# A change to a kernel

A Trainium2 kernel in raw Bass. Each change is traced through the code before it is run; then its result is given, and at the end why.

## The inputs

From the reference program:

~~~python
kernel_name = 'mk_xattn_ffn_d2_seqx_r8_1f18a5'
~~~

The reference program's inputs, by name, type and shape:

~~~text
x: float32 [8, 128, 128]
ctx_768: float32 [8, 128, 96]
L0_xattn_Wq: float32 [128, 128]
L0_xattn_bq: float32 [128]
L0_xattn_Wkv: float32 [256, 96]
L0_xattn_bkv: float32 [256]
L0_xattn_Wo: float32 [128, 128]
L0_xattn_bo: float32 [128]
L0_ffn_router_w: float32 [8, 128]
L0_ffn_expert_fc: float32 [8, 128, 512]
L0_ffn_expert_proj: float32 [8, 128, 512]
L1_xattn_Wq: float32 [128, 128]
L1_xattn_bq: float32 [128]
L1_xattn_Wk: float32 [96, 128]
L1_xattn_bk: float32 [128]
L1_xattn_Wv: float32 [96, 128]
L1_xattn_bv: float32 [128]
L1_xattn_Wo: float32 [128, 128]
L1_xattn_bo: float32 [128]
L1_ffn_Wg: float32 [128, 8]
L1_ffn_bg: float32 [8]
L1_ffn_W1: float32 [8, 128, 256]
L1_ffn_b1: float32 [8, 256]
L1_ffn_W2: float32 [8, 256, 128]
L1_ffn_b2: float32 [8, 128]
~~~

## The kernel

This version passes the check below. Parts that the changes do not touch are left out, as marked.

~~~python
import concourse.bass as bass
from concourse import mybir
from contextlib import ExitStack
import math
B, L, D = 8, 128, 128
M, DC = 128, 96
H, DH = 16, 8
E = 8
F0, F1 = 4 * D, 2 * D
N = B * L
P = 128
C0, C1 = F0 // P, F1 // P
HB = B // 2
HT = (N // 2 + E * (P - 1)) // P
TILES = 2 * HT
XS_PARTS = [(0, 2), (2, 6), (6, HT)]
# ... lines 17 to 23 stand in the diff
PTR = 8
TRR = 4
FLOOR = 2.0 ** -96
FLOOR_SHIFT = -CLAMP + 96 * math.log(2.0) / SCALE
GATE_EPS = 1e-9
LN_EPS = 1e-5
A_COLS = dict(wk=512, wv=128, bk=4, bv=1, bq=4, wq=512)
R_COLS = dict(wo0=128, bo0=128, rw=8, wk=512, wv=128, wq=512, bq=4, bk=4, bv=1, wo1=128, bo1=128,
              wg=8, bg=8)
A_FIRST = 512 + 128 + 4 + 1
def columns(sizes):
    at, out = 0, {}
    for name, n in sizes.items():
        out[name] = (at, at + n)
        at += n
    return out, at
A_AT, A_N = columns(A_COLS)
R_AT, R_N = columns(R_COLS)
def build(nc, x_in, ctx_in, wa_in, wr_in, fc_in, proj_in, w1_in, w2_in, b2_in, out):
# ... lines 43 to 48 left out
    with ctx:
        def sb(name, shape, dt=fp32):
            return ctx.enter_context(nc.sbuf_tensor(name, shape, dt))
        def sem(name):
            return ctx.enter_context(nc.semaphore(name))
        ident = sb("ident", [P, P])
        ones_bf = sb("ones_bf", [P, P], bf16)
        ones = sb("ones", [P, P])
        before = sb("before", [P, P], bf16)
# ... lines 58 to 69 left out
        w1 = fc[:].rearrange("p e f -> p (e f)")[:, 0:E * (F1 + C1)].rearrange("p (e f) -> p e f", e=E)
        w2 = proj[:].rearrange("p e c d -> p (e c d)")[:, 0:E * C1 * D].rearrange("p (e c d) -> p e c d", e=E, c=C1)
        b2 = sb("b2", [E, D])
        def wcol(layer, name):
            if layer == 0 and name in A_AT:
                lo, hi = A_AT[name]
                return wa[:, lo:hi]
            lo, hi = R_AT[name + str(layer) if name in ("wo", "bo") else name]
            return wr[:, lo:hi]
        xr = sb("xr", [P, B, D])
        xn = sb("xn", [P, B, D])
        xT = sb("xT", [P, N])
        q4 = sb("q4", [P, 4, N])
        k4 = sb("k4", [P, 4, N])
        vaug = sb("vaug", [P, B, H, 32])
        work = sb("work", [P, 4096])
        work2 = sb("work2", [P, 2048])
        mx = sb("mx", [P, B, H])
        mT = sb("mT", [H, TRR, L])
        PT = sb("PT", [P, PTR, 512])
        osb = sb("osb", [P, 2, 256])
        rc = sb("rc", [P, 2, H])
        att = sb("att", [P, 2, D])
        OT = sb("OT", [P, B, L])
# ... lines 94 to 97 left out
        qk_sums = sb("qk_sums", [P, 16])
# ... lines 99 to 127 left out
        p2 = sb("p2", [P, B, E])
        m1 = sb("m1", [P, B])
        m2 = sb("m2", [P, B])
        gsum = sb("gsum", [P, B])
        gates = sb("gates", [P, B, E])
        gT = sb("gT", [E, B, L])
        hT = work2[:].rearrange("p (h c n) -> p h c n", h=2, c=C1)
# ... lines 135 to 141 stand in the diff
        dve_chain, act_chain, pool_chain = sem("dve_chain"), sem("act_chain"), sem("pool_chain")
        ln_var, ln_rstd, ln_norm, ln_tr, ln_xT = (sem(n) for n in ("ln_var", "ln_rstd", "ln_norm", "ln_tr", "ln_xT"))
        bo_added = sem("bo_added")
# ... lines 145 to 151 stand in the diff
            sem(n) for n in ("o_ps", "o_sb", "t_ps", "att_sb", "a_ps", "ot_sb", "y_ps"))
        lg_ps, oh_rdy, cum_ps, slot_rdy, eid_rdy = (
            sem(n) for n in ("lg_ps", "oh_rdy", "cum_ps", "slot_rdy", "eid_rdy"))
        xsT_ps, xsT_sb, fc_rdy, h_ps, h_relu, h_sq, yt_ps, yt_sb = (
            sem(n) for n in ("xsT_ps", "xsT_sb", "fc_rdy", "h_ps", "h_relu", "h_sq", "yt_ps", "yt_sb"))
        lg1_ps, lg1_sub, lg1_exp, gates_rdy, gT_ps, gT_sb, b2_ps, b2_added = (
            sem(n) for n in ("lg1_ps", "lg1_sub", "lg1_exp", "gates_rdy", "gT_ps", "gT_sb", "b2_ps", "b2_added"))
        up_ps, hT_rdy, dn_ps, x_exp = (sem(n) for n in ("up_ps", "hT_rdy", "dn_ps", "x_exp"))
        s_out = sem("s_out")
        xs_in = [[sem(f"xs_in{h}_{i}") for i in range(len(XS_PARTS))] for h in range(2)]
        b_done = sem("b_done")
        y_out = [sem(f"y_out{i}") for i in range(YR)]
        moe_added = sem("moe_added")
        gathered = [sem(f"gathered{b}") for b in range(B)]
        CONSTS = 6
# ... lines 167 to 175 stand in the diff
        UP_BANK = ((3, 4), (5, 0))
        DN_BANK = (1, 2)
        ROUTE = 0
        H_BANK, XT_BANK, Y_BANK = (3, 4), 5, 1
        RING = [{}, {}]
        for layer in range(2):
            for n in range(STEPS):
                m = n - LAG
                if layer == 1 and n == 8:
                    for i in range(4, 8):
# ... lines 186 to 192 stand in the diff
                    RING[1]["guard"] = len(RING[1])
        ring_at = lambda layer, what: 3 + RING[layer][what] % 3
        ring_no = lambda layer, what: len(RING[0]) * layer + RING[layer][what] + 1
        XT_NO = lambda k, half: 2 * k + half + 1 - (k == 3)
        block = ctx.enter_context(nc.Block())
        @block.sync
        def _(sp):
            sp.dma_start(ctxT[:], ctx_in).then_inc(s_ctx, 16)
            sp.dma_start(wa[:, 0:A_FIRST], wa_in[:, 0:A_FIRST]).then_inc(s_wa, 16)
            sp.dma_start(wa[:, A_FIRST:A_N], wa_in[:, A_FIRST:A_N]).then_inc(s_wq, 16)
            sp.dma_start(wr[:], wr_in).then_inc(s_wr, 16)
            sp.dma_start(proj[:], proj_in).then_inc(s_fc, 16)
            sp.dma_start(b2[:], b2_in).then_inc(s_b2, 16)
            sp.wait_ge(pool_const, CONSTS)
            for h in range(2):
                sp.dma_start(slots_x[h].rearrange("(t p) d -> p t d", p=P),
                             zeros[:].unsqueeze(1).to_broadcast([P, HT, D])).then_inc(s_zero, 16)
# ... lines 210 to 217 stand in the diff
                sp.dma_start(xs[:, lo:hi, :],
                             slots_x[0].rearrange("(t p) d -> p t d", p=P)[:, lo:hi, :]).then_inc(xs_in[0][i], 16)
            for t in range(TILES):
                sp.wait_ge(yt_sb, t + 1)
# ... lines 222 to 230 stand in the diff
                             xr[:, 4 * half:4 * half + 4, :]).then_inc(s_out, 16)
            sp.wait_ge(s_out, 32)
        @block.gpsimd
        def _(pool):
            count = [0]
            def link(ins):
                count[0] += 1
# ... lines 238 to 240 left out
            nc.gpsimd.affine_select(out=ident[:], in_=ones[:], pattern=[[-1, P]], compare_op=ALU.is_equal,
# ... lines 242 to 258 left out
            def add_bo(layer, half):
# ... lines 260 to 262 left out
                nc.gpsimd.tensor_tensor(xr[:, sl, :], xr[:, sl, :],
                                        wcol(layer, "bo").unsqueeze(1).to_broadcast([P, 4, D]),
# ... lines 265 to 293 left out
                ins = nc.gpsimd.tensor_tensor(xr[:, b, :], xr[:, b, :], yg[:, b, :], ALU.add)
            ins.then_inc(moe_added, 1)
            rsqrt(2, 0)
            gather(1)
            rsqrt(2, 1)
            for j in range(4 * B):
                if j == 6:
# ... lines 301 to 307 stand in the diff
            rsqrt(3, 1)
        @block.scalar
        def _(act):
            act.dma_start(xr[:], x_in.rearrange("(b t) d -> t b d", t=L)).then_inc(s_x, 16)
            count = [0]
            def link(ins):
                count[0] += 1
                ins.then_inc(act_chain, 1)
                act.wait_ge(act_chain, count[0])
            def ln_evac(k, half):
                act.wait_ge(ln_tr, 2 * k + half + 1)
                if k == 1 and half == 0:
                    act.wait_ge(q_ps, 8)
                if k == 2:
                    act.wait_ge(lg_ps, half + 1)
                if k == 3 and half == 0:
                    act.wait_ge(q_ps, 16)
                nc.scalar.activation(xT[:, 512 * half:512 * half + 512], ps[:, LN_BANK[k][half], :],
                                     ACT.Copy).then_inc(ln_xT, 1)
            def ln_evac_ring():
                act.wait_ge(ln_tr, 6)
                act.wait_ge(lg_ps, 2)
                nc.scalar.activation(xT[:, 512:1024], ps[:, ring_at(1, "ln"), :], ACT.Copy).then_inc(b_done, 1)
            def keys_evac(layer, i):
                act.wait_ge(k_ps, 8 * layer + i + 1)
                half, k = divmod(i, 4)
                nc.scalar.activation(k4[:, k, 512 * half:512 * half + 512], ps[:, K_BANK[layer][i], :], ACT.Identity,
                                     bias=bk4[:, layer, k:k + 1],
                                     accum_out=qk_sums[:, i:i + 1] if layer else None).then_inc(k_sb, 1)
            def values_evac(half):
                act.wait_ge(v_ps, 2 + half + 1)
                src = ps[:, V_BANK[1][half], :].rearrange("p (q g x) -> p q g x", g=4, x=16)
                dst = vaug[:].rearrange("p b (c j g) x -> p (b c) j g x", c=2, j=2)
                for j in range(2):
                    ins = nc.scalar.activation(dst[:, 8 * half:8 * half + 8, j, :, 8 * j:8 * j + 8],
                                               src[:, :, :, 8 * j:8 * j + 8], ACT.Copy)
                ins.then_inc(v_sb, 1)
            def queries_evac(layer, i):
                act.wait_ge(q_ps, 8 * layer + i + 1)
                half, k = divmod(i, 4)
# ... lines 348 to 358 stand in the diff
            def attention(layer):
                def exp(j):
                    act.wait_ge(st_ps, SB(layer, j))
                    if SB(layer, j) > PTR:
                        act.wait_ge(o_ps, SB(layer, j) - PTR)
                    nc.scalar.activation(PT[:, j % PTR, :], ps[:, ring_at(layer, ("st", j)), :], ACT.Exp,
                                         scale=SCALE).then_inc(b_done, 1)
                def top_evac(b):
# ... lines 367 to 373 stand in the diff
                        act.wait_ge(t_ps, layer * B + b - 1)
                    nc.scalar.activation(osb[:, b % 2, :], ps[:, 6, 0:256], ACT.Copy).then_inc(o_sb, 1)
                for n in range(STEPS):
# ... lines 377 to 383 stand in the diff
                        top_evac(n // 2 - 1)
                    if 0 <= m < 2 * B:
                        exp(2 * m + 1)
                    if layer == 0 and n < 2:
                        keys_evac(0, 4 + 2 * n)
# ... lines 389 to 397 stand in the diff
                        guard_evac()
# ... lines 399 to 418 stand in the diff
                sl = slice(4 * half, 4 * half + 4)
                nc.scalar.activation(pr[:, sl, :], lg[:, sl, :], ACT.Exp, scale=1.0 / TEMP).then_inc(lg1_exp, 1)
            act.wait_ge(s_wa, 16)
            act.wait_ge(dve_const, 1)
            for i in range(4):
                keys_evac(0, i)
            ln_evac(0, 0)
            for i in range(4):
                queries_evac(0, i)
            attention(0)
            def fc_copy(t):
# ... lines 430 to 432 left out
                nc.scalar.activation(fcb[:, t % 2, :], fc[:, bass.ds(expert, 1), :].rearrange("p a f -> p (a f)"),
                                     ACT.Copy).then_inc(fc_rdy, 1)
# ... lines 435 to 439 left out
            for t in range(TILES):
# ... lines 441 to 450 left out
                if t == 21:
                    queries_evac(1, 0)
                    queries_evac(1, 1)
            queries_evac(1, 2)
            queries_evac(1, 3)
            attention(1)
            def gates_evac(half):
# ... lines 458 to 466 stand in the diff
                        act.wait_ge(dn_ps, idx - 1)
                    nc.scalar.activation(hT[:, idx % 2, c, :], ps[:, UP_BANK[idx % 2][c], :], ACT.Gelu,
                                         bias=w1[:, e, F1 + c:F1 + c + 1]).then_inc(hT_rdy, 1)
                if idx == 3:
# ... lines 471 to 478 stand in the diff
            count = [0]
            def link(ins):
                count[0] += 1
                ins.then_inc(dve_chain, 1)
                dve.wait_ge(dve_chain, count[0])
            def ln_stats(k, half):
                bs = range(4 * half, 4 * half + 4)
# ... lines 486 to 503 left out
            def v_evac(half):
                dve.wait_ge(v_ps, half + 1)
                src = ps[:, V_BANK[0][half], :].rearrange("p (q g x) -> p q g x", g=4, x=16)
# ... lines 507 to 510 left out
                ins.then_inc(v_sb, 1)
            def attention(layer):
                def tops(j):
                    dve.wait_ge(s_ps, SB(layer, j))
                    b, g = divmod(j, 4)
                    nc.vector.tensor_reduce(mx[:, b, 4 * g:4 * g + 4], ps[:, j % 3, :].rearrange("p (k m) -> p k m", m=M),
                                            axis=AX, op=ALU.max).then_inc(s_top, 1)
                def clip_tops(b):
                    dve.wait_ge(s_top, SB(layer, 4 * b + 3))
                    link(nc.vector.tensor_scalar(mx[:, b, :], mx[:, b, :], -CLAMP, CLAMP, ALU.max, ALU.min))
                    nc.vector.tensor_scalar(mx[:, b, :], mx[:, b, :], FLOOR_SHIFT, None, ALU.max).then_inc(top_clip, 1)
                def norm(b):
                    dve.wait_ge(t_ps, BB(layer, b))
                    t = ps[:, 7, 0:256].rearrange("p (q x) -> p q x", x=32)
                    link(nc.vector.reciprocal(rc[:, b % 2, :].rearrange("p (q j) -> p q j", j=2), t[:, :, 16:18]))
                    if layer * B + b >= 2:
                        dve.wait_ge(a_ps, layer * B + b - 1)
                    nc.vector.tensor_tensor(
                        att[:, b % 2, :].rearrange("p (q j d) -> p q j d", j=2, d=DH),
                        t[:, :, 0:16].rearrange("p q (j d) -> p q j d", d=DH),
                        rc[:, b % 2, :].rearrange("p (q j) -> p q j", j=2).unsqueeze(3).to_broadcast([P, 8, 2, DH]),
                        ALU.mult).then_inc(att_sb, 1)
                def ot(b):
                    dve.wait_ge(a_ps, BB(layer, b))
                    ins = nc.vector.tensor_scalar(OT[:, b, :], ps[:, 7, 256:384], wcol(layer, "bv"), None, ALU.add)
                    ins.then_inc(ot_sb, 1)
                def guarded(half):
                    dve.wait_ge(ot_sb, BB(1, 4 * half + 3))
                    sl = slice(4 * half, 4 * half + 4)
                    nc.vector.copy_predicated(OT[:, sl, :], nan_any[:, 0:1].unsqueeze(2).to_broadcast([P, 4, L]),
                                              vmean[:, sl].unsqueeze(2).to_broadcast([P, 4, L])).then_inc(ot_guarded, 1)
# ... lines 542 to 548 left out
                for n in range(STEPS):
# ... lines 550 to 556 left out
                        ln_stats(2, 1)
                    if layer == 1 and n == 6:
                        ln_normalise(2, 1)
                    if layer == 1 and n == 9:
                        guard_count()
                    if layer == 1 and n == 11:
                        guard_means()
# ... lines 564 to 588 stand in the diff
                    gate_probs(0)
                    gate_tops(0)
                    gate_values(0)
                ln_normalise(2 * layer + 1, 1)
            def guard_count():
                dve.wait_ge(b_done, ring_no(1, ("q", 7)))
                link(nc.vector.tensor_tensor(tn2[:], qk_sums[:], qk_sums[:], ALU.not_equal))
                nc.vector.tensor_reduce(nan_rows[:], tn2[:], axis=AX, op=ALU.add).then_inc(guard_cnt, 1)
            def guard_means():
                dve.wait_ge(b_done, ring_no(1, "guard"))
                nc.vector.tensor_scalar(vmean[:], gsb[:, 0:B], 1.0 / M, wcol(1, "bv"), ALU.mult, ALU.add).then_inc(nan_known, 1)
# ... lines 600 to 606 left out
            def first_max(src, top, onehot, bs=slice(0, B)):
                n = bs.stop - bs.start
                link(nc.vector.tensor_reduce(top[:, bs], src[:, bs, :], axis=AX, op=ALU.max))
                link(nc.vector.tensor_tensor(eq[:, bs, :], src[:, bs, :], top[:, bs].unsqueeze(2).to_broadcast([P, n, E]), ALU.is_equal))
# ... lines 611 to 613 left out
            def gate_logits(half):
                sl = slice(4 * half, 4 * half + 4)
                dve.wait_ge(lg1_ps, half + 1)
                link(nc.vector.tensor_tensor(lg[:, sl, :], ps[:, LG_BANK[half], 0:32].rearrange("p (b e) -> p b e", e=E),
                                             wcol(1, "bg").unsqueeze(1).to_broadcast([P, 4, E]), ALU.add))
# ... lines 619 to 641 left out
            def choose(h):
                bs = slice(HB * h, HB * h + HB)
                dve.wait_ge(lg_ps, h + 1)
                link(nc.vector.tensor_copy(lg[:, bs, :], ps[:, ROUTE, 0:E * HB].rearrange("p (b e) -> p b e", e=E)))
                first_max(lg, m1, oh, bs).then_inc(oh_rdy, 1)
# ... lines 647 to 678 left out
            link(nc.vector.tensor_reduce(shift_row[:], ident[:, DH:P:32], axis=AX, op=ALU.add))
            dve.wait_ge(s_wa, 16)
            nc.vector.tensor_scalar(bk4[:, 0, :], wcol(0, "bk"), shift_row[:, 0:1], None, ALU.subtract).then_inc(dve_const, 1)
# ... lines 682 to 691 left out
            nc.vector.tensor_scalar(bk4[:, 1, :], wcol(1, "bk"), shift_row[:, 0:1], None, ALU.subtract).then_inc(dve_const, 1)
            attention(0)
            choose(1)
# ... lines 695 to 729 left out
            for idx in range(2 * E):
                half, e = divmod(idx, E)
# ... lines 732 to 755 left out
        def _(pe):
            mm = nc.tensor.matmul
            def k_proj(layer, i):
                half, k = divmod(i, 4)
                mm(ps[:, K_BANK[layer][i], :], wcol(layer, "wk")[0:DC, P * k:P * k + P],
                   ctxT[:, 512 * half:512 * half + 512], start=True, stop=True).then_inc(k_ps, 1)
            def v_proj(layer, half):
                for i in range(4):
                    b = 4 * half + i
                    ins = mm(ps[:, V_BANK[layer][half], 128 * i:128 * i + 128], ctxT[:, M * b:M * b + M],
                             wcol(layer, "wv")[0:DC, :], start=True, stop=True)
                ins.then_inc(v_ps, 1)
            def ln_transpose(k, half):
                pe.wait_ge(ln_norm, 2 * k + half + 1)
                for i in range(4):
                    ins = nc.tensor.transpose(ps[:, LN_BANK[k][half], 128 * i:128 * i + 128], xn[:, 4 * half + i, :], ident[:])
                ins.then_inc(ln_tr, 1)
            def q_proj(layer, i):
                half, k = divmod(i, 4)
                if k == 0:
                    pe.wait_ge(ln_xT, 4 * layer + half + 1)
                mm(ps[:, Q_BANK[layer][i], :], wcol(layer, "wq")[:, P * k:P * k + P], xT[:, 512 * half:512 * half + 512],
                   start=True, stop=True).then_inc(q_ps, 1)
            def second_half(layer, n):
                if layer == 0 and n == 0:
                    pe.wait_ge(ln_xT, 1)
                    k_proj(0, 4)
                    pe.wait_ge(q_sb, 1)
                    k_proj(0, 5)
                if layer == 0 and n == 1:
                    pe.wait_ge(q_sb, 2)
                    k_proj(0, 6)
                    pe.wait_ge(q_sb, 4)
                    k_proj(0, 7)
                if layer == 0 and n == 2:
                    pe.wait_ge(k_sb, 5)
                    ln_transpose(0, 1)
                    pe.wait_ge(k_sb, 6)
# ... lines 794 to 820 stand in the diff
                    pe.wait_ge(ln_norm, 6)
# ... lines 822 to 848 stand in the diff
                        pe.wait_ge(t_row[b % TRR], 16 * ((BB(layer, b) - 1) // TRR + 1))
                    if ring_no(layer, ("st", 2 * m + 1)) > 3:
                        pe.wait_ge(b_done, ring_no(layer, ("st", 2 * m + 1)) - 3)
                def score(n, i, k):
                    b, u = divmod(n, 2)
                    r = 32 * (2 * u + i)
                    ins = mm(ps[:, (2 * n + i) % 3, P * k:P * k + P], q4[r:r + 32, k, L * b:L * b + L],
                             k4[r:r + 32, k, M * b:M * b + M], start=True, stop=True, tile_position=(r, 0))
                    if k == 3:
# ... lines 858 to 864 stand in the diff
                        ins.then_inc(st_ps, 1)
                def top_transpose(b):
                    if layer == 0:
# ... lines 868 to 891 stand in the diff
                        ins = mm(ps[32 * k:32 * k + 32, 6, 128 * c:128 * c + 128], vaug[:, b, 4 * g + k, :],
                                 PT[:, j % PTR, 128 * k:128 * k + 128], start=first, stop=not first,
                                 tile_position=(0, 32 * k))
# ... lines 895 to 904 stand in the diff
                def a_transpose(b):
                    pe.wait_ge(att_sb, BB(layer, b))
                    nc.tensor.transpose(ps[:, 7, 256:384], att[:, b % 2, :], ident[:]).then_inc(a_ps, 1)
                def out_proj(half):
                    pe.wait_ge(s_wr, 16)
                    pe.wait_ge(s_top, SB(layer, 4 * B - 3 + half))
                    if layer == 0 and half == 1:
                        pe.wait_ge(k_sb, 11)
                    if layer == 0:
                        pe.wait_ge(ot_sb, BB(0, 4 * half + 3))
                    else:
                        pe.wait_ge(ot_guarded, half + 1)
                    for i in range(4):
                        ins = mm(ps[:, y_bank(layer, half), 128 * i:128 * i + 128], OT[:, 4 * half + i, :], wcol(layer, "wo"),
                                 start=True, stop=True)
                    ins.then_inc(y_ps, 1)
                for n in range(STEPS):
                    m = n - LAG
# ... lines 923 to 931 left out
                                score(n, i, k)
                        for i in range(2):
                            if 0 <= m < 2 * B:
                                score_t(m, i, k)
                    if layer == 1 and n == 10:
                        pe.wait_ge(b_done, ring_no(1, "guard") - 3)
                        pe.wait_ge(guard_in, 1)
# ... lines 939 to 979 stand in the diff
                pe.wait_ge(ln_xT, XT_NO(3, half))
                for i in range(4):
                    b = 4 * half + i
                    ins = mm(ps[:, LG_BANK[half], E * i:E * i + E], xT[:, L * b:L * b + L], wcol(1, "wg"), start=True, stop=True)
                ins.then_inc(lg1_ps, 1)
# ... lines 985 to 992 stand in the diff
                    mm(ps[:, UP_BANK[idx % 2][c], :], w1[:, e, P * c:P * c + P], xT[:, 512 * half:512 * half + 512],
                       start=True, stop=True).then_inc(up_ps, 1)
            def expert_down(idx):
                e = idx % E
                pe.wait_ge(hT_rdy, C1 * (idx + 1))
                if idx == 0:
                    pe.wait_ge(lg1_sub, 1)
                if idx >= 2:
                    pe.wait_ge(x_exp, idx - 1)
                for i in range(4):
                    for c in range(C1):
                        ins = mm(ps[:, DN_BANK[idx % 2], P * i:P * i + P], hT[:, idx % 2, c, P * i:P * i + P], w2[:, e, c, :],
                                 start=(c == 0), stop=(c == C1 - 1))
                ins.then_inc(dn_ps, 1)
            def gates_transpose(half):
                pe.wait_ge(gates_rdy, half + 1)
                for i in range(4):
                    ins = nc.tensor.transpose(ps[0:E, GT_BANK[half], L * i:L * i + L], gates[:, 4 * half + i, :], ident[:])
                ins.then_inc(gT_ps, 1)
            def gated_b2(half):
                pe.wait_ge(gT_sb, half + 1)
                pe.wait_ge(s_b2, 16)
                for i in range(4):
                    ins = mm(ps[:, GT_BANK[half], D * i:D * i + D], gT[:, 4 * half + i, :], b2[:], start=True, stop=True)
                ins.then_inc(b2_ps, 1)
            def router(h):
                pe.wait_ge(ln_xT, 3 + h)
                if h == 0:
                    pe.wait_ge(k_sb, 9)
                if h == 1:
                    pe.wait_ge(eid_rdy, 1)
                for i in range(HB):
                    b = HB * h + i
                    ins = mm(ps[:, ROUTE, E * i:E * i + E], xT[:, L * b:L * b + L], wcol(0, "rw"), start=True, stop=True)
                ins.then_inc(lg_ps, 1)
            def ranks(h):
                pe.wait_ge(oh_rdy, h + 1)
                mine = oh[:, HB * h:HB * h + HB, :]
                mm(ps[:, ROUTE, 64:96], before[:], mine.rearrange("p b e -> p (b e)"), start=True, stop=False)
                for b in range(HB - 1):
                    mm(ps[:, ROUTE, 64 + E * (b + 1):96].rearrange("p (b e) -> p b e", e=E), ones_bf[:],
                       mine[:, b:b + 1, :].to_broadcast([P, HB - 1 - b, E]), start=False, stop=(b == HB - 2))
                for b in range(HB):
                    ins = mm(ps[:, ROUTE, 96:104], ones_bf[:], mine[:, b, :], start=(b == 0), stop=(b == HB - 1))
# ... lines 1037 to 1044 left out
            for i in range(3):
                q_proj(0, i)
            pe.wait_ge(k_sb, 4)
            q_proj(0, 3)
            attention(0)
            pe.wait_ge(k_sb, 12)
            ln_transpose(1, 1)
            router(1)
            def xs_transpose(t):
# ... lines 1054 to 1058 left out
                nc.tensor.transpose(ps[:, XT_BANK, 0:P], xs[:, t, :], ident[:]).then_inc(xsT_ps, 1)
            def up(t):
# ... lines 1061 to 1064 left out
                for c in range(C0):
                    ins = mm(ps[:, H_BANK[t % 2], P * c:P * c + P], fcb[:, t % 2, P * c:P * c + P], xsT[:, t % 2, :],
                             start=True, stop=True)
                ins.then_inc(h_ps, 1)
            def down(t):
# ... lines 1070 to 1073 left out
                for c in range(C0):
                    ins = mm(ps[:, Y_BANK, 0:D], h2[:, t % 2, P * c:P * c + P],
# ... lines 1076 to 1080 left out
            for t in range(TILES):
# ... lines 1082 to 1092 left out
                if t == 21:
                    q_proj(1, 0)
                    q_proj(1, 1)
            q_proj(1, 2)
            down(TILES - 1)
            q_proj(1, 3)
            pe.wait_ge(yt_sb, TILES)
            attention(1)
            for idx in range(2 * E):
                expert_down(idx)
                if idx + 2 < 2 * E:
                    expert_up(idx + 2)
# ... lines 1105 to 1117 left out
def kernel(**inputs):
# ... lines 1119 to 1121 left out
    def get(name):
        return np.asarray(inputs[name])
# ... lines 1124 to 1138 left out
    kv = get("L0_xattn_Wkv").reshape(H, 2, DH, DC)
    bkv = get("L0_xattn_bkv").reshape(H, 2, DH)
    layer0 = dict(
        wk=spaced(rows(kv[:, 0].reshape(D, DC).T)), wv=rows(kv[:, 1].reshape(D, DC)[vperm].T),
        wq=spaced(get("L0_xattn_Wq").T), bq=bias4(get("L0_xattn_bq")),
        bk=bias4(bkv[:, 0].reshape(D)), bv=bkv[:, 1].reshape(D)[vperm][:, None])
    rest = dict(
        wo0=get("L0_xattn_Wo").T[vperm], bo0=spread(get("L0_xattn_bo")), rw=get("L0_ffn_router_w").T,
        wk=spaced(rows(get("L1_xattn_Wk"))), wv=rows(get("L1_xattn_Wv")[:, vperm]), wq=spaced(get("L1_xattn_Wq")),
        bq=bias4(get("L1_xattn_bq")),
        bk=bias4(get("L1_xattn_bk")), bv=get("L1_xattn_bv")[vperm][:, None],
        wo1=get("L1_xattn_Wo")[vperm], bo1=spread(get("L1_xattn_bo")), wg=get("L1_ffn_Wg"), bg=spread(get("L1_ffn_bg")))
    arrays = dict(
        x=get("x").reshape(N, D),
        ctxT=get("ctx_768").reshape(B * M, DC).T,
        wa=np.concatenate([layer0[n] for n in A_COLS], axis=1),
        wr=np.concatenate([rest[n] for n in R_COLS], axis=1),
        fc=get("L0_ffn_expert_fc").transpose(1, 0, 2),
        proj=get("L0_ffn_expert_proj").reshape(E, D, C0, P).transpose(3, 0, 2, 1),
        w1=np.concatenate([get("L1_ffn_W1"), get("L1_ffn_b1").reshape(E, C1, P).transpose(0, 2, 1)], axis=2).transpose(1, 0, 2),
        w2=get("L1_ffn_W2").reshape(E, C1, P, D).transpose(2, 0, 1, 3),
        b2=get("L1_ffn_b2"))
# ... lines 1161 to 1169 left out
~~~

## The check

Each version is built for the chip and then run in the instruction-level simulator with its race detector on. The run must end, and the outputs must be finite and agree with the reference within bounds. A version can fail by a data race, a semaphore race, a deadlock, NaN or inf, wrong values, a read of memory that it has not written, or a refusal by the build. The simulator fills memory that was never written with NaN and refuses most reads of bytes that still belong to an earlier tile.

## Change 1, to the kernel above

~~~diff
--- before.py
+++ after.py
@@ -17,7 +17,7 @@
 SCALE = float(DH) ** -0.5
 CLAMP = 10000.0 / SCALE
 TEMP = 5.0
-LAG = 5
+LAG = 4
 YR = 4
 VLAG = LAG + 1
 STEPS = 2 * B + LAG + 3
@@ -135,7 +135,7 @@
         ps = ctx.enter_context(nc.psum_tensor("ps", [P, 8, 512], fp32))
         s_x, s_ctx, s_wa, s_wq, s_wr = sem("s_x"), sem("s_ctx"), sem("s_wa"), sem("s_wq"), sem("s_wr")
         s_fc, s_b2, s_zero = sem("s_fc"), sem("s_b2"), sem("s_zero")
-        s_w12 = sem("s_w12")
+        s_w12 = [sem(f"s_w12_{e}") for e in range(E)]
         scattered = [sem(f"scattered{h}") for h in range(2)]
         pool_const = sem("pool_const")
         dve_const = sem("dve_const")
@@ -145,7 +145,7 @@
         k_ps, k_sb, v_ps, v_sb, q_ps, q_sb = (sem(n) for n in ("k_ps", "k_sb", "v_ps", "v_sb", "q_ps", "q_sb"))
         guard_in, guard_cnt, guard_tot, nan_known, ot_guarded = (
             sem(n) for n in ("guard_in", "guard_cnt", "guard_tot", "nan_known", "ot_guarded"))
-        s_ps, s_top, top_clip, m_ps, m_sb = (sem(n) for n in ("s_ps", "s_top", "top_clip", "m_ps", "m_sb"))
+        s_ps, s_top, top_clip, m_ps = (sem(n) for n in ("s_ps", "s_top", "top_clip", "m_ps"))
         t_row = [sem(f"t_row{i}") for i in range(TRR)]
         st_ps, p_clamp = sem("st_ps"), sem("p_clamp")
         o_ps, o_sb, t_ps, att_sb, a_ps, ot_sb, y_ps = (
@@ -167,9 +167,12 @@
         SB = lambda l, j: 4 * B * l + j + 1
         BB = lambda l, b: l * B + b + 1
         y_bank = lambda layer, half: (2, 1 if layer == 0 else 7)[half]
+        Q_STEP = {4: (4,), 5: (5,), 6: (6, 7)}
+        QS = lambda layer, i: 4 * layer + i
+        FLIP = 2 * (1 - LAG % 2)
         K_BANK = [[0, 1, 2, 3, 4, 5, 6, 3], [0, 2, 1, 2, 3, 4, 5, 6]]
-        Q_BANK = [[5, 6, 7, 3, 6, 3, 5, 4], [2, 6, 7, 0]]
-        V_BANK = [[5, 4], [3, 4]]
+        Q_BANK = [[5, 6, 7, 3], [2, 6, 7, 0]]
+        V_BANK = [[5, 6], [4, 5]]
         LN_BANK = [[4, 4], [1, 2], [0, None], [0, 6]]
         LG_BANK = (1, 7)
         GT_BANK = (6, 7)
@@ -186,7 +189,13 @@
                         RING[1]["q", i] = len(RING[1])
                 if 0 <= m < 2 * B:
                     RING[layer]["st", 2 * m] = len(RING[layer])
+                if n % 2 == 0 and 2 <= n <= 2 * B:
+                    RING[layer]["top", n // 2 - 1] = len(RING[layer])
+                if 0 <= m < 2 * B:
                     RING[layer]["st", 2 * m + 1] = len(RING[layer])
+                if layer == 0:
+                    for i in Q_STEP.get(n, ()):
+                        RING[0]["q", i] = len(RING[0])
                 if layer == 1 and n == 7:
                     RING[1]["ln"] = len(RING[1])
                 if layer == 1 and n == 10:
@@ -210,8 +219,13 @@
             sp.dma_start(fc[:], fc_in).then_inc(s_fc, 16)
             def shift_rows(layer):
                 for b in range(B):
-                    sp.wait_ge(m_sb, BB(layer, b))
+                    sp.wait_ge(b_done, ring_no(layer, ("top", b)))
                     sp.dma_start(q4[DH:P:32, :, L * b:L * b + L], mT[:, b % TRR, :]).then_inc(t_row[b % TRR], 16)
+                    if layer == 1 and b >= 1:
+                        expert_weights(b - 1)
+            def expert_weights(e):
+                sp.dma_start(w1[:, e, :], w1_in[:, e, :]).then_inc(s_w12[e], 16)
+                sp.dma_start(w2[:, e], w2_in[:, e]).then_inc(s_w12[e], 16)
             shift_rows(0)
             sp.wait_ge(scattered[0], 16 * HB)
             for i, (lo, hi) in enumerate(XS_PARTS):
@@ -222,9 +236,8 @@
                 sp.dma_start(slots_y[t // HT][t % HT * P:(t % HT + 1) * P, :], ys[:, t % YR, :]).then_inc(y_out[t % YR], 16)
             sp.wait_ge(fc_rdy, TILES)
             sp.wait_ge(yt_ps, TILES)
-            sp.dma_start(w1, w1_in).then_inc(s_w12, 16)
-            sp.dma_start(w2, w2_in).then_inc(s_w12, 16)
             shift_rows(1)
+            expert_weights(E - 1)
             for half in range(2):
                 sp.wait_ge(x_exp, E * (half + 1))
                 sp.dma_start(out.rearrange("(b t) d -> t b d", t=L)[:, 4 * half:4 * half + 4, :],
@@ -301,7 +314,7 @@
                     add_bo(1, 0)
                 if j == 10:
                     add_bo(1, 1)
-                if j == 4 * B - 6:
+                if j == 4 * B - 8:
                     rsqrt(3, 0)
                 pool.wait_ge(b_done, ring_no(1, ("st", j)))
                 nc.gpsimd.tensor_scalar(PT[:, j % PTR, :], PT[:, j % PTR, :], 1.0, FLOOR, ALU.min, ALU.max).then_inc(p_clamp, 1)
@@ -348,11 +361,11 @@
                 nc.scalar.activation(q4[:, k, 512 * half:512 * half + 512], ps[:, Q_BANK[layer][i], :], ACT.Identity,
                                      bias=wcol(layer, "bq")[:, k:k + 1],
                                      accum_out=qk_sums[:, 8 + i:9 + i] if layer else None).then_inc(q_sb, 1)
-            def queries_evac_ring(i):
-                act.wait_ge(q_ps, 8 + i + 1)
-                nc.scalar.activation(q4[:, i % 4, 512:1024], ps[:, ring_at(1, ("q", i)), :], ACT.Identity,
-                                     bias=wcol(1, "bq")[:, i % 4:i % 4 + 1],
-                                     accum_out=qk_sums[:, 8 + i:9 + i]).then_inc(b_done, 1)
+            def queries_evac_ring(layer, i):
+                act.wait_ge(q_ps, 8 * layer + i + 1)
+                nc.scalar.activation(q4[:, i % 4, 512:1024], ps[:, ring_at(layer, ("q", i)), :], ACT.Identity,
+                                     bias=wcol(layer, "bq")[:, i % 4:i % 4 + 1],
+                                     accum_out=qk_sums[:, 8 + i:9 + i] if layer else None).then_inc(b_done, 1)
             def guard_evac():
                 act.wait_ge(guard_tot, 1)
                 nc.scalar.activation(gsb[:], ps[:, ring_at(1, "guard"), 0:B + 1], ACT.Copy).then_inc(b_done, 1)
@@ -367,7 +380,8 @@
                     act.wait_ge(m_ps, BB(layer, b))
                     if BB(layer, b) > TRR:
                         act.wait_ge(t_row[b % TRR], 16 * ((BB(layer, b) - 1) // TRR))
-                    nc.scalar.activation(mT[:, b % TRR, :], ps[0:H, 7, 384:512], ACT.Copy).then_inc(m_sb, 1)
+                    nc.scalar.activation(mT[:, b % TRR, :], ps[0:H, ring_at(layer, ("top", b)), 0:L],
+                                         ACT.Copy).then_inc(b_done, 1)
                 def o_evac(b):
                     act.wait_ge(o_ps, SB(layer, 4 * b + 3))
                     if layer * B + b >= 2:
@@ -377,7 +391,7 @@
                     m = n - LAG
                     if layer == 1 and n == 8:
                         for i in range(4, 8):
-                            queries_evac_ring(i)
+                            queries_evac_ring(1, i)
                     if 0 <= m < 2 * B:
                         exp(2 * m)
                     if n % 2 == 0 and 2 <= n <= 2 * B:
@@ -389,9 +403,9 @@
                         keys_evac(0, 5 + 2 * n)
                     if layer == 0 and n == 2:
                         ln_evac(0, 1)
-                    if layer == 0 and n in (3, 4):
-                        queries_evac(0, 2 * n - 2)
-                        queries_evac(0, 2 * n - 1)
+                    if layer == 0:
+                        for i in Q_STEP.get(n, ()):
+                            queries_evac_ring(0, i)
                     if layer == 1 and n == 7:
                         ln_evac_ring()
                     if layer == 1 and n == 10:
@@ -399,20 +413,20 @@
                     b, last = divmod(n - VLAG, 2)
                     if last and 0 <= b < B:
                         o_evac(b)
-                    if layer == 0 and n == 18:
+                    if layer == 0 and n == 17:
                         ln_evac(1, 0)
-                    if layer == 0 and n == 17:
+                    if layer == 0 and n == 16:
                         keys_evac(1, 0)
-                    if layer == 0 and 19 <= n <= 21:
-                        keys_evac(1, n - 18)
+                    if layer == 0 and 18 <= n <= 20:
+                        keys_evac(1, n - 17)
                     if layer == 1 and n < 2:
                         keys_evac(1, 4 + 2 * n)
                         keys_evac(1, 5 + 2 * n)
                     if layer == 1 and n in (2, 3):
                         values_evac(n - 2)
-                    if layer == 1 and n == 20:
+                    if layer == 1 and n == 19:
                         ln_evac(3, 0)
-                    if layer == 1 and n == 22:
+                    if layer == 1 and n == 21:
                         gate_exp(0)
             def gate_exp(half):
                 act.wait_ge(lg1_sub, half + 1)
@@ -458,9 +472,9 @@
                 act.wait_ge(gT_ps, half + 1)
                 nc.scalar.activation(gT[:, 4 * half:4 * half + 4, :].rearrange("p b l -> p (b l)"),
                                      ps[0:E, GT_BANK[half], :], ACT.Copy).then_inc(gT_sb, 1)
-            act.wait_ge(s_w12, 32)
             for idx in range(2 * E):
                 e = idx % E
+                act.wait_ge(s_w12[e], 32)
                 for c in range(C1):
                     act.wait_ge(up_ps, C1 * idx + c + 1)
                     if idx >= 2:
@@ -471,8 +485,9 @@
                     ln_evac(3, 1)
                 if idx == 5:
                     gate_exp(1)
+                if idx == 6:
                     gates_evac(0)
-                if idx == 10:
+                if idx == 11:
                     gates_evac(1)
         @block.vector
         def _(dve):
@@ -564,25 +579,26 @@
                     b, odd = divmod(n, 2)
                     if layer == 1 and odd and b < B:
                         clip_tops(b)
-                    if n == 16:
+                    if n == 15:
                         add_and_stats(0)
-                    if layer == 0 and n == 18:
+                    if layer == 0 and n == 17:
                         ln_normalise(1, 0)
+                    if layer == 0 and n == 19:
+                        choose(0)
+                    late, second = divmod(n - VLAG, 2)
+                    if not second and 1 <= late <= B:
+                        norm(late - 1)
+                    if second and 1 <= late <= B:
+                        ot(late - 1)
+                    if layer == 1 and n in (14, 22):
+                        guarded(n // 16)
                     if layer == 0 and n == 20:
-                        choose(0)
-                    if not odd and VLAG + 2 <= n <= VLAG + 2 * B:
-                        norm((n - VLAG - 2) // 2)
-                    if odd and VLAG + 3 <= n <= VLAG + 1 + 2 * B:
-                        ot((n - VLAG - 3) // 2)
-                    if layer == 1 and n in (15, 23):
-                        guarded(n // 16)
-                    if layer == 0 and n == 21:
                         place(0)
-                    if layer == 0 and n == 23:
+                    if layer == 0 and n == 22:
                         place_experts(0)
-                    if layer == 1 and n == 18:
+                    if layer == 1 and n == 17:
                         ln_normalise(3, 0)
-                    if layer == 1 and n == 21:
+                    if layer == 1 and n == 20:
                         gate_logits(0)
                 add_and_stats(1)
                 if layer == 1:
@@ -794,27 +810,22 @@
                     v_proj(0, 0)
                 if layer == 0 and n == 3:
                     pe.wait_ge(k_sb, 7)
-                    q_proj(0, 4)
-                    pe.wait_ge(k_sb, 8)
-                    q_proj(0, 5)
                     v_proj(0, 1)
-                if layer == 0 and n == 4:
-                    pe.wait_ge(v_sb, 1)
-                    q_proj(0, 6)
-                    pe.wait_ge(v_sb, 2)
-                    q_proj(0, 7)
+                if layer == 0:
+                    for i in Q_STEP.get(n, ()):
+                        query(0, i)
                 if layer == 1 and n == 0:
                     k_proj(1, 4)
                     k_proj(1, 5)
                 if layer == 1 and n == 1:
                     k_proj(1, 6)
-                    pe.wait_ge(q_sb, 10)
+                    pe.wait_ge(q_sb, QS(1, 2))
                     k_proj(1, 7)
                 if layer == 1 and n == 2:
-                    pe.wait_ge(k_sb, 13)
+                    pe.wait_ge(k_sb, 14)
                     v_proj(1, 0)
                 if layer == 1 and n == 3:
-                    pe.wait_ge(k_sb, 14)
+                    pe.wait_ge(k_sb, 15)
                     v_proj(1, 1)
                 if layer == 1 and n == 7:
                     pe.wait_ge(b_done, ring_no(1, "ln") - 3)
@@ -822,27 +833,30 @@
                     for i in range(4):
                         ins = nc.tensor.transpose(ps[:, ring_at(1, "ln"), 128 * i:128 * i + 128], xn[:, 4 + i, :], ident[:])
                     ins.then_inc(ln_tr, 1)
+            def query(layer, i):
+                pe.wait_ge(b_done, ring_no(layer, ("q", i)) - 3)
+                mm(ps[:, ring_at(layer, ("q", i)), :], wcol(layer, "wq")[:, P * (i - 4):P * (i - 4) + P], xT[:, 512:1024],
+                   start=True, stop=True).then_inc(q_ps, 1)
             def second_queries():
                 pe.wait_ge(b_done, ring_no(1, "ln"))
                 for i in range(4, 8):
-                    pe.wait_ge(b_done, ring_no(1, ("q", i)) - 3)
-                    mm(ps[:, ring_at(1, ("q", i)), :], wcol(1, "wq")[:, P * (i - 4):P * (i - 4) + P], xT[:, 512:1024],
-                       start=True, stop=True).then_inc(q_ps, 1)
+                    query(1, i)
             def attention(layer):
                 def scores(n):
                     b, u = divmod(n, 2)
                     if u == 0 and b % 4 == 0:
                         pe.wait_ge(k_sb, 8 * layer + b + 4)
-                        if layer == 1 and b == 4:
-                            pe.wait_ge(b_done, ring_no(1, ("q", 7)))
+                        if b == 4:
+                            pe.wait_ge(b_done, ring_no(layer, ("q", 7)))
                         else:
-                            pe.wait_ge(q_sb, 8 * layer + b + 4)
+                            pe.wait_ge(q_sb, QS(layer, 4))
                     if n >= 1:
                         pe.wait_ge(s_top, SB(layer, 2 * n - 2))
                 def scores_t(m):
                     b, u = divmod(m, 2)
                     if m == 0 and layer == 0:
-                        pe.wait_ge(q_sb, 8)
+                        pe.wait_ge(ln_xT, 2)
+                        pe.wait_ge(v_sb, 1)
                     if m == 0 and layer == 1:
                         pe.wait_ge(v_sb, 4)
                     if u == 0:
@@ -858,7 +872,7 @@
                         ins.then_inc(s_ps, 1)
                 def score_t(m, i, k):
                     b, u = divmod(m, 2)
-                    r = 32 * (2 * u + i)
+                    r = 32 * ((2 * u + i) ^ FLIP)
                     ins = mm(ps[:, ring_at(layer, ("st", 2 * m + i)), P * k:P * k + P], k4[r:r + 32, k, M * b:M * b + M],
                              q4[r:r + 32, k, L * b:L * b + L], start=True, stop=True, tile_position=(r, 0))
                     if k == 3:
@@ -868,24 +882,24 @@
                         pe.wait_ge(s_top, SB(layer, 4 * b + 3))
                     else:
                         pe.wait_ge(top_clip, b + 1)
-                    at = b - 4
                     if b == 0:
-                        pe.wait_ge(q_sb, 8 * layer + 3)
-                    if at >= 0:
-                        pe.wait_ge(ot_sb, BB(layer, at))
-                    elif b > 0:
-                        pe.wait_ge(m_sb, BB(layer, b - 1))
-                    nc.tensor.transpose(ps[0:H, 7, 384:512], mx[:, b, :], ident[:]).then_inc(m_ps, 1)
+                        pe.wait_ge(k_sb, 8 + 5 * layer)
+                    if b == 1 and layer == 1:
+                        pe.wait_ge(v_sb, 4)
+                    if ring_no(layer, ("top", b)) > 3:
+                        pe.wait_ge(b_done, ring_no(layer, ("top", b)) - 3)
+                    nc.tensor.transpose(ps[0:H, ring_at(layer, ("top", b)), 0:L], mx[:, b, :], ident[:]).then_inc(m_ps, 1)
                 def values(j):
-                    b, g = divmod(j, 4)
+                    b, at = divmod(j, 4)
+                    g = at ^ FLIP
                     c, first = g // 2, g % 2 == 0
                     if layer == 0:
                         pe.wait_ge(b_done, ring_no(0, ("st", j)))
                     else:
                         pe.wait_ge(p_clamp, j + 1)
-                    if g == 0:
+                    if at == 0:
                         if b % 4 == 0:
-                            pe.wait_ge(v_sb, 2 * layer + b // 4 + 1)
+                            pe.wait_ge(v_sb, 2 * layer + 2)
                         if b > 0:
                             pe.wait_ge(o_sb, BB(layer, b - 1))
                     for k in range(4):
@@ -895,10 +909,10 @@
                     ins.then_inc(o_ps, 1)
                 def o_transpose(b):
                     pe.wait_ge(o_sb, BB(layer, b))
-                    if b + 4 <= B:
-                        pe.wait_ge(m_sb, BB(layer, b + 3))
                     if b > 0:
                         pe.wait_ge(ot_sb, BB(layer, b - 1))
+                    else:
+                        pe.wait_ge(q_sb, QS(layer, 3))
                     for c in range(2):
                         ins = nc.tensor.transpose(ps[:, 7, 128 * c:128 * c + 128], osb[:, b % 2, 128 * c:128 * c + 128], ident[:])
                     ins.then_inc(t_ps, 1)
@@ -939,41 +953,41 @@
                         pe.wait_ge(guard_cnt, 1)
                         mm(ps[:, ring_at(1, "guard"), 0:B], wcol(1, "wv")[0:DC, :], ctxsum[:], start=True, stop=True)
                         mm(ps[:, ring_at(1, "guard"), B:B + 1], ones[:], nan_rows[:], start=True, stop=True).then_inc(guard_tot, 1)
-                    odd = n % 2
-                    if odd and VLAG + 3 <= n <= VLAG + 1 + 2 * B:
-                        a_transpose((n - VLAG - 3) // 2)
-                    if not odd and 2 <= n <= 2 * B:
+                    late, second = divmod(n - VLAG, 2)
+                    if second and 1 <= late <= B:
+                        a_transpose(late - 1)
+                    if n % 2 == 0 and 2 <= n <= 2 * B:
                         top_transpose(n // 2 - 1)
                     second_half(layer, n)
-                    if n == 16:
+                    if n == 15:
                         out_proj(0)
                     if 0 <= n - VLAG < 2 * B:
                         values(2 * (n - VLAG))
                         values(2 * (n - VLAG) + 1)
-                    if not odd and VLAG + 2 <= n <= VLAG + 2 * B:
-                        o_transpose((n - VLAG - 2) // 2)
-                    if layer == 0 and n == 17:
+                    if not second and 1 <= late <= B:
+                        o_transpose(late - 1)
+                    if layer == 0 and n == 16:
                         pe.wait_ge(s_top, SB(0, 4 * B - 1))
                         k_proj(1, 0)
-                    if layer == 0 and n == 18:
+                    if layer == 0 and n == 17:
                         ln_transpose(1, 0)
                         k_proj(1, 1)
-                    if layer == 0 and n == 19:
+                    if layer == 0 and n == 18:
                         router(0)
                         k_proj(1, 2)
-                    if layer == 0 and n == 20:
+                    if layer == 0 and n == 19:
                         pe.wait_ge(k_sb, 10)
                         k_proj(1, 3)
                         ranks(0)
-                    if layer == 1 and n == 19:
+                    if layer == 1 and n == 18:
                         pe.wait_ge(s_top, SB(1, 4 * B - 2))
                         ln_transpose(3, 0)
-                    if layer == 1 and n == 21:
+                    if layer == 1 and n == 20:
                         pe.wait_ge(s_top, SB(1, 4 * B - 1))
                         gate_scores(0)
+                    if layer == 1 and n == 21:
+                        expert_up(0)
                     if layer == 1 and n == 22:
-                        expert_up(0)
-                    if layer == 1 and n == 23:
                         expert_up(1)
                 out_proj(1)
             def gate_scores(half):
@@ -985,8 +999,9 @@
             def expert_up(idx):
                 half, e = divmod(idx, E)
                 if idx == 0:
-                    pe.wait_ge(s_w12, 32)
                     pe.wait_ge(b_done, ring_no(1, ("st", 4 * B - 1)))
+                if idx < E:
+                    pe.wait_ge(s_w12[e], 32)
                 if idx >= 2:
                     pe.wait_ge(hT_rdy, C1 * (idx - 1))
                 for c in range(C1):
~~~

### Trace

1. The diff in order.
- LAG 5→4, so VLAG=5 and STEPS=23.
- `s_w12` becomes eight semaphores; `m_sb` goes.
- `Q_STEP`, `QS` and `FLIP`=2 are new. `Q_BANK[0]` is cut to four; V_BANK becomes [5,6] and [4,5].
- RING gains "top" and layer-0 "q" entries (banks 3 to 5).
- SP: shift rows wait on `b_done`; expert weights load per expert.
- Pool: `rsqrt(3, 0)` moves from j=26 to j=24.
- Act: ring query evacuation, top evacuation into the ring, steps shifted, per-expert weight wait, gates evacuations moved.
- DVE: steps shifted, norm and ot follow VLAG's parity.
- PE: `query`, changed waits, flipped row groups, shifted steps.

2. Does ring numbering match Act's order? RING per step: layer-1 q at n=8, st 2m, top, st 2m+1, layer-0 q, ln, guard. Act: `queries_evac_ring(1, i)`, `exp(2 * m)`, `top_evac`, `exp(2 * m + 1)`, ring queries, `ln_evac_ring`, `guard_evac`. They agree. Layer 0 indices: top0=0; n=4: st0=1, top1=2, st1=3, q4=4; n=5: 5, 6, q5=7; n=6: st4=8, top2=9, st5=10, q6=11, q7=12. Only Act increments `b_done`, so every value has one meaning.

3. First users of banks 3, 4, 5 in layer 0.
- top0 takes bank 3, last held by k7. `pe.wait_ge(k_sb, 8 + 5 * layer)` asks for 8, so k7 is out. Act evacuates k7 at n=1, before top0 at n=2.
- st0 takes bank 4, last held by `ln_transpose(0,1)`; `pe.wait_ge(ln_xT, 2)` covers it.
- top1 takes bank 5, last held by v half 0; `pe.wait_ge(v_sb, 1)` precedes it on PE.
- st1 takes bank 3 and waits for `b_done` 1, which is top0.
- q4 takes bank 4 and waits for 5-3=2, which is st0. It reads `xT[:, 512:1024]`, already covered by `ln_xT` 2.

4. Layer 1. Keys sit in 3, 4, 5, 6 for k4 to k7. v0 in bank 4 waits `k_sb` 14, meaning k5 evacuated; v1 in bank 5 waits 15, meaning k6. top0 in bank 3 waits 13, meaning k4. st0 and top1 wait `v_sb` 4. Values in bank 6 follow k7, which Act evacuates at n=1 ahead of `values_evac` in its FIFO; `v_sb` 4 therefore comes after.

5. Does PE issuing st 2m+1 before top upset a bank? At n=6, st5 (number 11) waits for 8, which is q5 of the step before; top2 (10) waits for 7. Neither waits on an entry not yet issued. At layer 1, n=10, PE issues guard before top4, with ring order st12, top4, st13, guard. Of the ring's entries, guard waits for st12's exp only, which Act runs before `top_evac(4)`. No cycle there. At n=8, st9 waits for q7, already issued by `second_queries`, whose call is left out.

6. Query counts. Layer 0 now gives four `q_sb`, so layer 1 ends at 8: QS(0,4)=4, QS(1,4)=8. `k_proj(1,7)` needs bank 6 from q1: QS(1,2)=6, right. o_transpose b=0 needs bank 7 from q2: QS(0,3)=3 and QS(1,3)=7, right. Scores for b=4 at n=8 wait for ring q7, evacuated at n=6 in layer 0.

7. Could the `v_sb` 1 wait at n=4 stop PE before scores(4) while DVE is behind? v_proj halves are issued at n=2 and 3. The step at which DVE calls `v_evac` is left out. A call at n=2 or n=3 is harmless; nothing printed puts it later.

8. FLIP. score_t takes rows 32*((2u+i)^2), so j%4 = 0,1,2,3 holds groups 2,3,0,1. `g = at ^ FLIP` selects the same groups in `vaug[:, b, 4 * g + k, :]`. Accumulation runs c=1 (start at g=2, add at g=3), then c=0. The PSUM page of the Trainium skill says a new start clears bits, not data, across bank × quadrant; c=1 is already complete when c=0 starts. `if at == 0` keeps the bank-6 wait on the first group.

9. Shift rows. b's top is at n=2b+2; its score_t starts at n=2b+4 and waits `t_row`. Act's mT reuse wait keeps its count: layer 1 b=0 gives 32. The DMA overwrites q4's row only after b's scores were reduced. For b≥4 the query evacuation precedes the top's ring number.

10. Late pipeline. Values b run at n=2b+5 and 2b+6, o_evac at 2b+6, o_transpose and norm at 2b+7, a_transpose and ot at 2b+8. For b=3 these end at 14, so out_proj(0) at 15 is met; for b=7 they end at 22, the last step. Layer 1's `guarded` at 14 and 22 follows ot(3) and ot(7) in the same DVE step. Exp(j) waits for values(j-8), three steps earlier.

11. Bank reuse at the tail, layer 0. out_proj(0) in bank 2 waits for tops(29), whose bank is 29%3=2. k_proj(1,0) at 16 waits for all 32 tops. Half 1 in bank 1 waits SB of 30, one short of tops(31), but the n=16 wait covers 31 and `k_sb` 11 covers k2. Router(0) at 18 has `ln_xT` 3 and `k_sb` 9; k_proj(1,2) in bank 1 follows that. k_proj(1,3) waits `k_sb` 10, evacuated at n=18. choose(0) at 19 precedes norm(6), but needs only router(0) from PE 18; ranks(0) then gets `oh_rdy`, and place(0) at 20 gets its counts.

12. Tail, layer 1. ln_transpose(3,0) in bank 0 waits tops(30), bank 0. gate_scores(0) in bank 1 waits tops(31). expert_up(0) in banks 3,4 waits for st31, the last ring entry (top7 is at n=16). expert_up(1) uses 5 and 0; bank 0 was evacuated under the `ln_xT` 6 wait. out_proj(1) in bank 7 waits `ot_guarded` 2.

13. Pool at j=24 waits on statistics from DVE n=15. That needs out_proj(0), whose values end at j=15, while st23 belongs to n=15. Values(24) come at n=17. No loop.

14. Expert weights: SP has waited `fc_rdy` and `yt_ps` for TILES before overwriting aliases of fc and proj. Calls give e=0..6 for b=1..7, then 7. Both DMAs of an expert add 16, and consumers ask for the full 32. PE waits in `expert_up` for idx<E, before that expert's `expert_down`; Act waits before reading w1's bias. `expert_weights` is defined before `shift_rows` is called.

15. Gates: `gates_evac(0)` now follows gelu 6, needing expert_up(6) and expert_down(4), both in PE's loop trip 4. `gates_evac(1)` follows gelu 11. PE's calls of `gates_transpose` and `gated_b2` are left out; a PE wait for `gT_sb` in trip 3 would hang, but no printed line places one there.

16. No printed line breaks. The riskiest new access is the top transpose sharing banks 3 to 5, closed by `pe.wait_ge(b_done, ring_no(layer, ("top", b)) - 3)` and the first-use waits. The residual risk is a hang at the gate steps or `v_evac`. The forecast is a pass.

Verdict before the run: it passes the check (chance of passing: 82 in 100).

### Result

The version passed the check.

## Why change 1 passed

A near version failed with a semaphore race:

~~~text
SemaphoreRace: PE (I-4539) waits for semaphore $108 s_w12 >= 32, which can be met by SP (I-132) (incremented it to 16), SP (I-133) (incremented it to 32) and also by SP (I-158) (incremented it to 240), SP (I-159) (incremented it to 256): on hardware the wait may pass after either.
~~~

From that version to this one:

~~~diff
--- before.py
+++ after.py
@@ -136,5 +136,5 @@
         s_x, s_ctx, s_wa, s_wq, s_wr = sem("s_x"), sem("s_ctx"), sem("s_wa"), sem("s_wq"), sem("s_wr")
         s_fc, s_b2, s_zero = sem("s_fc"), sem("s_b2"), sem("s_zero")
-        s_w12 = sem("s_w12")
+        s_w12 = [sem(f"s_w12_{e}") for e in range(E)]
         scattered = [sem(f"scattered{h}") for h in range(2)]
         pool_const = sem("pool_const")
@@ -225,6 +225,6 @@
                         expert_weights(b - 1)
             def expert_weights(e):
-                sp.dma_start(w1[:, e, :], w1_in[:, e, :]).then_inc(s_w12, 16)
-                sp.dma_start(w2[:, e], w2_in[:, e]).then_inc(s_w12, 16)
+                sp.dma_start(w1[:, e, :], w1_in[:, e, :]).then_inc(s_w12[e], 16)
+                sp.dma_start(w2[:, e], w2_in[:, e]).then_inc(s_w12[e], 16)
             shift_rows(0)
             sp.wait_ge(scattered[0], 16 * HB)
@@ -475,5 +475,5 @@
             for idx in range(2 * E):
                 e = idx % E
-                act.wait_ge(s_w12, 32 * (e + 1))
+                act.wait_ge(s_w12[e], 32)
                 for c in range(C1):
                     act.wait_ge(up_ps, C1 * idx + c + 1)
@@ -1002,5 +1002,5 @@
                     pe.wait_ge(b_done, ring_no(1, ("st", 4 * B - 1)))
                 if idx < E:
-                    pe.wait_ge(s_w12, 32 * (e + 1))
+                    pe.wait_ge(s_w12[e], 32)
                 if idx >= 2:
                     pe.wait_ge(hT_rdy, C1 * (idx - 1))
~~~

The easiest place to break is loading the expert weights in parts. Sixteen SP DMAs, two per expert, are never waited on by SP between them, and PE and Act consume expert by expert. The passing lines give each expert its own count: `sp.dma_start(w1[:, e, :], w1_in[:, e, :]).then_inc(s_w12[e], 16)`, the same for w2, and `pe.wait_ge(s_w12[e], 32)` and `act.wait_ge(s_w12[e], 32)`. Two increments of 16 feed each semaphore, so 32 means that both loads have landed.

The near version put all sixteen on one `s_w12` and waited for `32 * (e + 1)`. The message shows PE's wait for 32 with I-132 and I-133 (16, 32) as the expected sources and I-158 and I-159 (240, 256) as others that can meet it; these are likely expert 0's and expert 7's pairs, since sixteen loads reach 256.

The rule comes from the message and from the Trainium skill's DMA page: completion is not in order of issue, and when DMAs in flight share a semaphore, a later one's early engine completions can fill an earlier one's count. On a chip a matmul could then read weights not yet landed (not run).

The trace in hindsight. The forecast was right. Step 14 decided it: it found two increments of 16 per expert and consumers asking for the full 32. It did not say why one shared semaphore would fail, and step 16 named the shared top banks as the riskiest access instead. Steps 7 and 15 rested on left-out lines, the `v_evac` calls and PE's calls of `gates_transpose` and `gated_b2`, and step 5 on the left-out call of `second_queries`. The pass settles the hang doubts of steps 7 and 15 for the simulator; it settles nothing about the chip.

To carry over. When one bulk load is split into several DMAs that are in flight together and consumed part by part, check that each part has its own semaphore and that its wait asks for the full count; a running threshold on a shared one does not say which DMA has landed.
